# Re-interleaving the last phase: routing of the second half, early expert products, weight copies, transposes and an extra PE warm-up, across GpSimd, ScalarE, TensorE and VectorE

A Trainium2 kernel in raw Bass, reviewed for correctness before it was run.

## The reference

~~~python
import numpy as np
import jax
import jax.numpy as jnp
def _softmax(x, axis=-1):
    return jax.nn.softmax(x, axis=axis)
def _gelu(x):
    return jax.nn.gelu(x, approximate=True)
def _silu(x):
    return jax.nn.silu(x)
def _sigmoid(x):
    return jax.nn.sigmoid(x)
def _layernorm(x, axis=-1, eps=1e-05):
    m = jnp.mean(x, axis=axis, keepdims=True)
    v = jnp.var(x, axis=axis, keepdims=True)
    return (x - m) / jnp.sqrt(v + eps)
def _scatter_add(tgt, idx, src, axis=0):
    return tgt.at[idx].add(src)
def _segment_sum(src, seg, n):
    return jax.ops.segment_sum(src, seg, n)
kernel_name = 'mk_metaformer_d1_conv_nhwc128_r4_08b6ea'
def setup_inputs(seed: int=0):
    np.random.seed(seed)
    _w = jnp.asarray
    def _rec_inputs():
        import jax
        import jax.numpy as jnp
        _gk = jax.random.key(seed)
        x = -0.000125 + 0.9999 * jax.random.normal(jax.random.fold_in(_gk, 1), (1, 128, 128, 32), jnp.float32)
        return x
    x = _rec_inputs()
    def _L0_conv_setup():
        import jax, jax.numpy as jnp
        import numpy as np
        D_PAIR = 32
        C = 32
        LN_EPS = 1e-05
        def _layernorm(x, w, b):
            m = jnp.mean(x, axis=-1, keepdims=True)
            v = jnp.var(x, axis=-1, keepdims=True)
            return (x - m) * jax.lax.rsqrt(v + LN_EPS) * w + b
        key = jax.random.key(seed)
        ks = jax.random.split(key, 12)
        B, N = (1, 128)
        Z_raw = jax.random.normal(ks[0], (B, N, N, D_PAIR), dtype=jnp.float32)
        Z_mask_row = jnp.ones((B, N, N), dtype=jnp.float32)
        s = 1.0 / np.sqrt(D_PAIR)
        return {'Z_raw': Z_raw, 'Z_mask_row': Z_mask_row, 'ln1_w': jnp.ones((D_PAIR,), jnp.float32), 'ln1_b': jnp.zeros((D_PAIR,), jnp.float32), 'lrp_w': jax.random.normal(ks[1], (2 * C, D_PAIR), jnp.float32) * s, 'lrp_b': jnp.zeros((2 * C,), jnp.float32), 'gate_w': jax.random.normal(ks[2], (2 * C, D_PAIR), jnp.float32) * (0.02 * s), 'gate_b': jnp.ones((2 * C,), jnp.float32), 'og_w': jax.random.normal(ks[3], (D_PAIR, D_PAIR), jnp.float32) * (0.02 * s), 'og_b': jnp.ones((D_PAIR,), jnp.float32), 'ln2_w': jnp.ones((C,), jnp.float32), 'ln2_b': jnp.zeros((C,), jnp.float32), 'op_w': jax.random.normal(ks[4], (D_PAIR, D_PAIR), jnp.float32) * (0.02 * s), 'out_bias': jnp.zeros((D_PAIR,), jnp.float32)}
    _L0_conv_all = _L0_conv_setup()
    _L0_conv_in = {k: v for k, v in _L0_conv_all.items() if k in ('Z_mask_row', 'ln1_w', 'ln1_b', 'lrp_w', 'lrp_b', 'gate_w', 'gate_b', 'og_w', 'og_b', 'ln2_w', 'ln2_b', 'op_w', 'out_bias')}
    del _L0_conv_all
    def _L0_ffn_setup():
        import jax, jax.numpy as jnp
        import numpy as np
        B, N, D, C, E, K = (8, 2048, 32, 32, 8, 2)
        key = jax.random.key(seed)
        k0, k1, k2 = jax.random.split(key, 3)
        x = jax.random.normal(k0, (B, N, D), dtype=jnp.float32)
        router_w = jax.random.normal(k1, (D, E), dtype=jnp.float32) * 0.05
        router_b = jnp.zeros((E,), dtype=jnp.float32)
        expert_w = jax.random.normal(k2, (E, D, C), dtype=jnp.float32) * (1.0 / np.sqrt(D))
        expert_b = jnp.zeros((E, C), dtype=jnp.float32)
        return {'x': x, 'router_w': router_w, 'router_b': router_b, 'expert_w': expert_w, 'expert_b': expert_b}
    _L0_ffn_all = _L0_ffn_setup()
    _L0_ffn_in = {k: v for k, v in _L0_ffn_all.items() if k in ('router_w', 'router_b', 'expert_w', 'expert_b')}
    del _L0_ffn_all
    return {'x': x, 'L0_conv_Z_mask_row': _L0_conv_in['Z_mask_row'], 'L0_conv_ln1_w': _L0_conv_in['ln1_w'], 'L0_conv_ln1_b': _L0_conv_in['ln1_b'], 'L0_conv_lrp_w': _L0_conv_in['lrp_w'], 'L0_conv_lrp_b': _L0_conv_in['lrp_b'], 'L0_conv_gate_w': _L0_conv_in['gate_w'], 'L0_conv_gate_b': _L0_conv_in['gate_b'], 'L0_conv_og_w': _L0_conv_in['og_w'], 'L0_conv_og_b': _L0_conv_in['og_b'], 'L0_conv_ln2_w': _L0_conv_in['ln2_w'], 'L0_conv_ln2_b': _L0_conv_in['ln2_b'], 'L0_conv_op_w': _L0_conv_in['op_w'], 'L0_conv_out_bias': _L0_conv_in['out_bias'], 'L0_ffn_router_w': _L0_ffn_in['router_w'], 'L0_ffn_router_b': _L0_ffn_in['router_b'], 'L0_ffn_expert_w': _L0_ffn_in['expert_w'], 'L0_ffn_expert_b': _L0_ffn_in['expert_b']}
def reference(x, L0_conv_Z_mask_row, L0_conv_ln1_w, L0_conv_ln1_b, L0_conv_lrp_w, L0_conv_lrp_b, L0_conv_gate_w, L0_conv_gate_b, L0_conv_og_w, L0_conv_og_b, L0_conv_ln2_w, L0_conv_ln2_b, L0_conv_op_w, L0_conv_out_bias, L0_ffn_router_w, L0_ffn_router_b, L0_ffn_expert_w, L0_ffn_expert_b):
    import jax
    import jax.numpy as jnp
    def _L0_conv_ref(Z_raw, Z_mask_row, ln1_w, ln1_b, lrp_w, lrp_b, gate_w, gate_b, og_w, og_b, ln2_w, ln2_b, op_w, out_bias):
        import jax, jax.numpy as jnp
        import numpy as np
        D_PAIR = 32
        C = 32
        LN_EPS = 1e-05
        def _layernorm(x, w, b):
            m = jnp.mean(x, axis=-1, keepdims=True)
            v = jnp.var(x, axis=-1, keepdims=True)
            return (x - m) * jax.lax.rsqrt(v + LN_EPS) * w + b
        z = _layernorm(Z_raw, ln1_w, ln1_b)
        g = jax.nn.sigmoid(z @ gate_w.T + gate_b)
        proj = (z @ lrp_w.T + lrp_b) * Z_mask_row[..., None] * g
        left, right = jnp.split(proj, 2, axis=-1)
        tri = jnp.einsum('bikc,bjkc->bijc', left, right)
        go = jax.nn.sigmoid(tri @ og_w.T + og_b)
        z2 = _layernorm(tri, ln2_w, ln2_b) @ op_w.T
        return tri + go * (z2 + out_bias)
    def _L0_ffn_ref(x, router_w, router_b, expert_w, expert_b):
        import jax, jax.numpy as jnp
        import numpy as np
        B, N, D, C, E, K = (8, 2048, 32, 32, 8, 2)
        router_probs = jax.nn.softmax(x @ router_w + router_b, axis=-1)
        top_p, top_i = jax.lax.top_k(router_probs, K)
        top_p = top_p / jnp.sum(top_p, axis=-1, keepdims=True)
        expert_out = jnp.einsum('bnd,edc->bnec', x, expert_w) + expert_b
        gathered = jnp.take_along_axis(expert_out, top_i[..., None], axis=2)
        return jnp.einsum('bnk,bnkc->bnc', top_p, gathered)
    def _gn(v, G=32, eps=1e-05):
        B_, H_, W_, C_ = v.shape
        g = v.reshape(B_, H_, W_, G, C_ // G)
        m = jnp.mean(g, axis=(1, 2, 4), keepdims=True)
        s = jnp.var(g, axis=(1, 2, 4), keepdims=True)
        return ((g - m) / jnp.sqrt(s + eps)).reshape(v.shape)
    def _ln_c(v, eps=1e-06):
        m = jnp.mean(v, axis=-1, keepdims=True)
        s = jnp.var(v, axis=-1, keepdims=True)
        return (v - m) / jnp.sqrt(s + eps)
    def _ln_t(v, eps=1e-05):
        m = jnp.mean(v, axis=-1, keepdims=True)
        s = jnp.var(v, axis=-1, keepdims=True)
        return (v - m) / jnp.sqrt(s + eps)
    def _to_tokens(v):
        B_, H_, W_, C_ = v.shape
        return v.reshape(B_, H_ * W_, C_)
    def _from_tokens(t, like):
        return t.reshape(like.shape)
    x = x + _L0_conv_ref(_ln_c(x), L0_conv_Z_mask_row, L0_conv_ln1_w, L0_conv_ln1_b, L0_conv_lrp_w, L0_conv_lrp_b, L0_conv_gate_w, L0_conv_gate_b, L0_conv_og_w, L0_conv_og_b, L0_conv_ln2_w, L0_conv_ln2_b, L0_conv_op_w, L0_conv_out_bias)
    t = _to_tokens(x)
    t = t + _L0_ffn_ref(_ln_t(t), L0_ffn_router_w, L0_ffn_router_b, L0_ffn_expert_w, L0_ffn_expert_b)
    x = _from_tokens(t, x)
    return x
_drawn_inputs = setup_inputs
def setup_inputs(seed=0):
    import zlib
    import numpy as np
    out = dict(_drawn_inputs(seed))
    spreads = {'L0_conv_Z_mask_row': (1.0, 0.2),
     'L0_conv_ln1_w': (1.0, 0.2),
     'L0_conv_ln1_b': (0.0, 0.1),
     'L0_conv_lrp_b': (0.0, 0.1),
     'L0_conv_gate_b': (1.0, 0.2),
     'L0_conv_og_b': (1.0, 0.6),
     'L0_conv_ln2_w': (1.0, 0.6),
     'L0_conv_ln2_b': (0.0, 2.0),
     'L0_conv_out_bias': (0.0, 0.592),
     'L0_ffn_router_b': (0.0, 0.1),
     'L0_ffn_expert_b': (0.0, 0.8)}
    factors = {'L0_conv_gate_w': 5.398, 'L0_conv_og_w': 22.866, 'L0_conv_op_w': 8.0}
    for name, (base, spread) in spreads.items():
        noise = np.random.default_rng([zlib.crc32(name.encode()), seed]).standard_normal(out[name].shape)
        drawn = base * np.exp(spread * noise) if base else spread * noise
        out[name] = jnp.asarray(drawn.astype(out[name].dtype))
    for name, factor in factors.items():
        out[name] = (out[name] * factor).astype(out[name].dtype)
    return out
~~~

## The kernel before

This version passed the check below.

Parts that the change does not touch are left out, as marked.

~~~python
from contextlib import ExitStack
import concourse.bass as bass
from concourse import mybir
P = 128
N = 128
C = 32
E = 8
R = P // C
F1 = 4 * C
G = 8
JG = N // G
W = JG * C
CH = JG // R
WARM = 11
PARTS = 3
KW = R * PARTS * E
PIECES = [(0, 1), (1, 1), (2, 1), (3, 1), (4, 2), (6, 2)]
ROOTED = 4
GUESS = 0x5F3759DF - (1 << 22) - (1 << 31)
ITERATIONS = 3
LN_C_EPS = 1e-6
LN_EPS = 1e-5
ALU = mybir.AluOpType
ACT = mybir.ActivationFunctionType
# ... lines 25 to 27 left out
AX_X = mybir.AxisListType.X
EARLY = [("w1", R * F1), ("b1", F1), ("ln1_w", 1), ("ln1_b", 1), ("centre", P), ("mean", P), ("ident", P)]
LATE = [("mask", N), ("w4", R * 2 * C), ("router", R * E), ("expert", 2 * C), ("expert_b", 2 * C), ("ln2_w", 1), ("ln2_b", 1),
# ... lines 31 to 37 left out
def bass_metaformer(nc, x_k, x_i, early, late, out):
    ecol, EW = columns(EARLY)
    lcol, LW = columns(LATE)
    with ExitStack() as ctx:
        def sb(name, width, dt=F32):
            return ctx.enter_context(nc.sbuf_tensor(name, [P, width], dt))
        def sem(name):
            return ctx.enter_context(nc.semaphore(name))
        def grid(ap, inner=C):
            return ap.rearrange("p (j c) -> p j c", c=inner)
        ps = ctx.enter_context(nc.psum_tensor("ps", [P, 8, 512], F32))
# ... lines 49 to 64 left out
        nmean, ssum, std, rstd = (stats[:, n * N:(n + 1) * N] for n in range(4))
        ones_b = sb("ones_b", P, BF16)
        warm = sb("warm", W, BF16)
        lnb = sb("lnb", P)
        lnb2 = sb("lnb2", P)
# ... lines 70 to 97 left out
        s_late = sem("late_loaded")
        s_xk = [sem(f"xk_loaded{n}") for n in range(len(PIECES))]
        s_xi = sem("xi_loaded")
        s_ones = sem("ones_ready")
# ... lines 102 to 104 left out
        s_sum = sem("sum_ready")
        s_cent = [sem(f"centred{n}") for n in range(len(PIECES))]
        s_sq = sem("squares_ready")
        s_var = sem("variance_ready")
# ... lines 109 to 159 left out
        s_pick2 = [sem(f"second_picked{n}") for n in range(2)]
        s_w2 = [sem(f"second_weighed{n}") for n in range(2)]
        block = ctx.enter_context(nc.Block())
        SPREAD = [2, 3, 6, 7]
        def prod(slot, n):
            return (tri, triF)[slot][:, n * W:(n + 1) * W]
        POOL_N = [0, 4]
        VECTOR_N = [n for n in range(2 * R) if n not in POOL_N]
        VECTOR_UP_TO = [sum(n <= 2 * r + 1 for n in VECTOR_N) for r in range(R)]
        POOL_UP_TO = [sum(n <= 2 * r + 1 for n in POOL_N) for r in range(R)]
# ... lines 170 to 175 left out
        TURNS = [("x", 0), ("x", 1), ("x", 2), ("x", 3), ("w", 0), ("w", 1), ("w", 2), ("w", 3),
                 ("x", 4), ("x", 5), ("x", 6), ("x", 7), ("w", 4), ("w", 5), ("w", 6), ("w", 7)]
        def turns_up_to(kind, g):
            return TURNS.index((kind, g)) + 1
        def w3part(n, part):
            return w3[:, :].rearrange("p (h j n e) -> p h j n e", h=2, n=PARTS, e=E)[:, n, :, part, :]
# ... lines 182 to 187 left out
        def groups(eng, body):
            body(0, 0)
            body(1, 1)
            with eng.Fori(1, G // 2) as turn:
                body(turn * 2, 0)
                body(turn * 2 + 1, 1)
        def ahead(eng, first, then):
            first(0, 0)
            first(1, 1)
            then(0, 0)
            first(2, 0)
            then(1, 1)
            with eng.Fori(1, G // 2 - 1) as turn:
                first(turn * 2 + 1, 1)
                then(turn * 2, 0)
                first(turn * 2 + 2, 0)
                then(turn * 2 + 1, 1)
            first(G - 1, 1)
            then(G - 2, 0)
            then(G - 1, 1)
        def between(eng, start, before, first, after):
            start()
            with eng.Fori(1, G // 2 - 1) as turn:
                for n in range(2):
                    before(turn * 2 + n, n)
                    first(turn * 2 + (n + 1), 1 - n)
                    after(turn * 2 + n, n)
            before(G - 2, 0)
            first(G - 1, 1)
            after(G - 2, 0)
            before(G - 1, 1)
            after(G - 1, 1)
        HN = N // 2
# ... lines 221 to 232 left out
        def _(sp):
            for n in range(len(PIECES)):
                sp.dma_start(piece(xk, n, C), piece(x_k, n, C)).then_inc(s_xk[n], 16)
                if n == 0:
# ... lines 237 to 239 left out
            for g in range(0, G, 2):
                sp.wait_ge(s_turns, turns_up_to("x", g + 1))
                for r in range(R):
                    if g >= 4:
                        sp.wait_ge(s_pr, len(VECTOR_N) * (g - 3) + VECTOR_UP_TO[r])
                        sp.wait_ge(s_pp, len(POOL_N) * (g - 3) + POOL_UP_TO[r])
                    to = xrep(g, r, groups=2)
                    for e in range(R):
# ... lines 248 to 255 left out
        def _(pool):
            pool.memset(ones_b[:, :], 1.0).then_inc(s_ones, 1)
            pool.memset(warm[:, :], 1.0).then_inc(s_ones, 1)
            def centred(n):
                pool.wait_ge(s_mean, n)
# ... lines 261 to 278 left out
            pool.tensor_copy(lnb2[:, :], lcp("ln2_b").broadcast_to([P, P])).then_inc(s_p2, 1)
            with pool.Fori(1, G // 2) as turn:
                for n in range(2):
                    for p in range(2):
                        masked(turn * 2 + n, n, p)
            pool.wait_ge(s_xi, 16)
            pool.wait_ge(s_trs, 4)
            pool.wait_ge(s_trd, 4)
            def residual(g, slot):
                pool.tensor_tensor(xi[:, bass.ds(g * W, W)], xi[:, bass.ds(g * W, W)],
                                   tri[:, bass.ds(g * W, W)], ALU.add).then_inc(s_res, 1)
            groups(pool, residual)
            def shifted(g, slot):
                pool.wait_ge(s_u1, g + 1)
                v = grid(sq[:, slot * W:(slot + 1) * W])
                pool.tensor_tensor(v, v, cb[:, :].unsqueeze(1).broadcast_to([P, JG, C]), ALU.add)\
                    .then_inc(s_u2, 1)
            groups(pool, shifted)
            def rank(n, at):
                v = grid(tk[at][:, n * HN * E:(n + 1) * HN * E], E)
                pool.wait_ge(s_cand[n], at // 2 + 1)
                pool.tensor_tensor(v, v, lcp("prio").unsqueeze(1).broadcast_to([P, HN, E]),
                                   ALU.mult).then_inc(s_rank[n], 1)
            def xhat(g):
                v = grid(x1c[:, g * W:(g + 1) * W])
                pool.tensor_tensor(v, v, rstd[:, g * JG:(g + 1) * JG].unsqueeze(2).broadcast_to([P, JG, C]),
                                   ALU.mult).then_inc(s_xh, 1)
            def second_weighed(n):
                v = grid(tk[2][:, n * HN * E:(n + 1) * HN * E], E)
                pool.wait_ge(s_pick2[n], 1)
                pool.wait_ge(s_prob[n], 1)
                pool.tensor_tensor(v, v, pair[:, 2 * N + n * HN:2 * N + (n + 1) * HN].unsqueeze(2)
                                   .broadcast_to([P, HN, E]), ALU.mult).then_inc(s_w2[n], 1)
            pool.wait_ge(s_rstd, 1)
            xhat(0)
            xhat(1)
            rank(0, 0)
            xhat(2)
            rank(0, 2)
            xhat(3)
            second_weighed(0)
            pool.wait_ge(s_rstd, 2)
            xhat(4)
            xhat(5)
            rank(1, 0)
            xhat(6)
            rank(1, 2)
            xhat(7)
            second_weighed(1)
            for g in range(G):
                wait(pool, s_y, g - 1)
                for a, n in enumerate(POOL_N):
                    pool.wait_ge(s_wc, len(POOL_N) * g + (a + 1))
                    pool.wait_ge(s_xr[g // 2 % 2][n // 2], replicated(g))
                    pool.tensor_tensor(prod(g % 2, n), wcopy[:, a * W:(a + 1) * W], xrep(g, n // 2),
                                       ALU.mult).then_inc(s_pp, 1)
        @block.scalar
        def _(act):
            def square_piece(n):
                act.wait_ge(s_cent[n], 1)
                act.activation(squares(n), piece(xk, n, C), ACT.Square).then_inc(s_sq, 1)
            def root_piece(n):
                act.wait_ge(s_var, n + 1)
                act.activation(piece(std, n), piece(ssum, n), ACT.Sqrt).then_inc(s_std, 1)
            def evacuate(g, slot):
                act.wait_ge(s_tp, g + 1)
                act.activation(fring[:, slot * W:(slot + 1) * W], ps[:, 4 * slot, :], ACT.Copy, bias=1.0).then_inc(s_xT, 1)
            act.wait_ge(s_ones, 1)
            act.activation(pair[:, 0:1], ones_b[:, 0:1], ACT.Sqrt)
            square_piece(0)
            act.wait_ge(s_early, 16)
            act.activation(w1in[:, :], ecp("w1"), ACT.Identity, scale=ecp("ln1_w")).then_inc(s_lnb, 1)
            act.activation(lnb[:, :], ecp("mean"), ACT.Identity, scale=ecp("ln1_b")).then_inc(s_lnb, 1)
            root_piece(0)
            square_piece(1)
            evacuate(0, 0)
            square_piece(2)
            root_piece(1)
            square_piece(3)
            root_piece(2)
            def gate(p):
                def body(g, slot):
                    act.wait_ge(s_proj, 2 * g + (p + 1))
                    act.activation(grid(gates[:, (2 * slot + p) * W:(2 * slot + p + 1) * W], 2 * C),
                                   half(slot, p)[:, :, 0:2 * C], ACT.Sigmoid).then_inc(s_gate, 1)
                return body
            def start():
                evacuate(1, 1)
                root_piece(3)
                gate(0)(0, 0)
                gate(1)(0, 0)
                gate(0)(1, 1)
                evacuate(2, 0)
                square_piece(4)
                gate(1)(1, 1)
                square_piece(5)
            between(act, start, gate(0), evacuate, gate(1))
            for b in range(0, 8, 2):
                act.wait_ge(s_tri, b + 1)
                act.activation(grid(tri[:, :])[:, :, 4 * b:4 * b + 4].rearrange("p j c -> p c j"),
                               ps[:, b, :].rearrange("p (c j) -> p c j", c=4), ACT.Copy).then_inc(s_trs, 1)
            def triF_copy(g, slot):
                act.wait_ge(s_t4, g + 1)
                act.activation(triF[:, bass.ds(g * W, W)], ps[:, slot, :], ACT.Copy).then_inc(s_f4, 1)
            def square4(g, slot):
# ... lines 384 to 416 left out
                lo, hi = n * HN, (n + 1) * HN
                act.wait_ge(s_diff[n], 1)
                act.activation(pair[:, 2 * N + lo:2 * N + hi], pair[:, N + lo:N + hi], ACT.Sigmoid)\
                   .then_inc(s_prob[n], 1)
                act.activation(pair[:, 3 * N + lo:3 * N + hi], pair[:, N + lo:N + hi], ACT.Sigmoid,
                               scale=-1.0).then_inc(s_prob[n], 1)
            def round_part(n, part):
                act.wait_ge(s_rem[n], part + 1)
                act.activation(w3part(n, part), grid(tk[0][:, n * HN * E:(n + 1) * HN * E], E),
                               ACT.Copy).then_inc(s_part[n], 1)
            def turn_copy(kind, g):
                t = turns_up_to(kind, g)
                act.wait_ge(s_turned, t)
                bank = ps[:, (t - 1) % 2, :]
                if kind == "w":
                    act.activation(w3F[0:KW, g * W:(g + 1) * W], bank[0:KW, 0:W // 2].bitcast(BF16),
                                   ACT.Copy).then_inc(s_turns, 1)
                    return
                if g >= 4:
                    for r in range(R):
                        act.wait_ge(s_xr[g // 2 % 2][r], replicated(g - 4))
                act.activation(xF[:, g % 4 * W:(g % 4 + 1) * W], bank, ACT.Copy, bias=1.0).then_inc(s_turns, 1)
            def weights_copy(g, a):
                act.wait_ge(s_wb, 8 * g + (POOL_N[a] + 1))
                wait(act, s_pp, len(POOL_N) * g + (a + 1 - len(POOL_N)))
                act.activation(wcopy[:, a * W:(a + 1) * W], ps[:, SPREAD[POOL_N[a] % 4], :], ACT.Copy).then_inc(s_wc, 1)
            def result(g, slot):
                act.wait_ge(s_bk, g + 1)
                act.activation(result_T[:, bass.ds(g * W, W)], ps[:, 4 + slot, :], ACT.Copy).then_inc(s_o, 1)
            def step(g, slot):
                for a in range(len(POOL_N)):
                    weights_copy(g, a)
                result(g - 2, slot)
            turn_copy("x", 0)
            turn_copy("x", 1)
            probabilities(0)
            turn_copy("x", 2)
            turn_copy("x", 3)
            for part in range(PARTS):
                round_part(0, part)
            turn_copy("w", 0)
            turn_copy("w", 1)
            probabilities(1)
            weights_copy(0, 0)
            turn_copy("w", 2)
            turn_copy("w", 3)
            for a in range(1, len(POOL_N)):
                weights_copy(0, a)
            round_part(1, 0)
            weights_copy(1, 0)
            round_part(1, 1)
            for a in range(1, len(POOL_N)):
                weights_copy(1, a)
            round_part(1, 2)
            for kind, g in TURNS[turns_up_to("w", 3):turns_up_to("w", 5)]:
                turn_copy(kind, g)
            step(2, 0)
            turn_copy("w", 6)
            turn_copy("w", 7)
            step(3, 1)
            with act.Fori(2, G // 2) as turn:
                for n in range(2):
                    step(turn * 2 + n, n)
            result(G - 2, 0)
            result(G - 1, 1)
        @block.tensor
        def _(pe):
            pe.wait_ge(s_ones, 2)
            for n in range(WARM):
                pe.matmul(ps[:, 6, :], ones_b[:, :], warm[:, :], start=True, stop=True)
            pe.wait_ge(s_lnb, 2)
            pe.matmul(ps[:, 7, :], lnb[:, :], ecp("w1"), start=True, stop=False)
            pe.matmul(ps[:, 7, :], centre, w1in[:, :], start=False, stop=True).then_inc(s_brow, 1)
            def turn_x(g, slot):
                pe.wait_ge(s_xs, g + 1)
                wait(pe, s_lr, 2 * g - 3)
                for q in range(CH):
                    t = pe.transpose(ps[:, 4 * slot, q * P:(q + 1) * P],
                                     ering[:, slot * W + q * P:slot * W + (q + 1) * P], ident)
                t.then_inc(s_tp, 1)
            def project(p):
                def body(g, slot):
                    if p == 0:
                        pe.wait_ge(s_xT, g + 1)
                    else:
                        wait(pe, s_lr, 2 * g - 2)
                    for q in range(2 * p, 2 * p + 2):
                        m = pe.matmul(ps[:, 4 * slot + q, :], fring[:, slot * W + q * P:slot * W + (q + 1) * P],
                                      w1[:, :], start=True, stop=True)
                    m.then_inc(s_proj, 1)
                return body
            def start():
                turn_x(0, 0)
                pe.wait_ge(s_w1, 1)
                project(0)(0, 0)
                turn_x(1, 1)
                project(1)(0, 0)
                project(0)(1, 1)
                project(1)(1, 1)
                turn_x(2, 0)
            between(pe, start, project(0), turn_x, project(1))
            pe.wait_ge(s_p2, 2)
            pe.wait_ge(s_lr, 2 * G - 2)
            pe.matmul(ps[:, 3, 0:R * 2 * C], lnb2[:, :], lcp("w4"), start=True, stop=True).then_inc(s_brow, 1)
            pe.matmul(ps[:, 3, R * 2 * C:2 * R * 2 * C], centre, w4in[:, :], start=True, stop=True).then_inc(s_brow, 1)
            pe.matmul(ps[:, 2, 0:R * E], centre, lcp("router"), start=True, stop=True).then_inc(s_brow, 1)
            pe.matmul(ps[:, 2, R * E:R * E + 2 * C], centre, lcp("expert"), start=True, stop=True).then_inc(s_brow, 1)
            pe.wait_ge(s_lr, 2 * G)
            for c in range(C):
                if c == 8:
                    pe.wait_ge(s_w4, 1)
                m = pe.matmul(ps[:, c // 4, (c % 4) * N:(c % 4 + 1) * N], lr[:, c * N:(c + 1) * N],
                              lr[:, (C + c) * N:(C + c + 1) * N], start=True, stop=True)
                if c % 4 == 3:
                    m.then_inc(s_tri, 1)
# ... lines 532 to 535 left out
            def centre_tri(g):
# ... lines 537 to 539 left out
                for q in range(CH):
                    m = pe.matmul(ps[:, 2 + g % 2, q * P:(q + 1) * P], triF[:, g * W + q * P:g * W + (q + 1) * P],
                                  centre, start=True, stop=True)
                m.then_inc(s_c4, 1)
            pe.wait_ge(s_trs, 4)
# ... lines 545 to 552 left out
            def gate_update(g):
# ... lines 554 to 558 left out
                for q in range(CH):
                    chunk = triF[:, g * W + q * P:g * W + (q + 1) * P]
                    cols = slice(q * P, (q + 1) * P)
                    pe.matmul(ps[:, 4 + 2 * (g % 2), cols], chunk, w4[:, 0:P], start=True, stop=False)
                    pe.matmul(ps[:, 4 + 2 * (g % 2), cols], ones_b[:, :], bias4[:, :], start=False, stop=True)
                    m = pe.matmul(ps[:, 5 + 2 * (g % 2), cols], chunk, w4[:, P:2 * P], start=True, stop=True)
                m.then_inc(s_go, 1)
            def turn_x1(g):
# ... lines 567 to 570 left out
            def centre_x1(g):
# ... lines 572 to 575 left out
                for q in range(CH):
                    m = pe.matmul(ps[:, 2 + q // 2, (q % 2) * R * (C + E):(q % 2 + 1) * R * (C + E)],
                                  x1F[:, g * W + q * P:g * W + (q + 1) * P], rcm[:, :], start=True, stop=True)
                m.then_inc(s_c5, 1)
            for t in range(G + X1_LAG + 1):
# ... lines 581 to 586 left out
                if t > X1_LAG:
                    centre_x1(t - X1_LAG - 1)
            def turn_to_F(kind, g):
                t = turns_up_to(kind, g)
                wait(pe, s_turns, t - 2)
                if kind == "x":
                    pe.wait_ge(s_xh, g + 1)
                else:
                    pe.wait_ge(s_part[g // (G // 2)], PARTS)
                bank = ps[:, (t - 1) % 2, :]
                for q in range(CH):
                    if kind == "x":
                        m = pe.transpose(bank[:, q * P:(q + 1) * P], x1c[:, g * W + q * P:g * W + (q + 1) * P], ident)
                    else:
                        n = g * CH + q
                        m = pe.transpose(bank[0:KW, q * P // 2:(q + 1) * P // 2].bitcast(BF16),
                                         w3[:, n * KW:(n + 1) * KW], ident_b[:, :])
                m.then_inc(s_turned, 1)
            def used_before(numbers, n):
                if n >= 4:
                    return sum(m <= n - 4 for m in numbers)
                return sum(m <= n + 4 for m in numbers) - len(numbers)
            def spread(g, slot, r):
                for h in range(2):
                    n = 2 * r + h
                    if (n + 4) % 8 in POOL_N:
                        wait(pe, s_wc, len(POOL_N) * g + used_before(POOL_N, n))
                    else:
                        wait(pe, s_pr, len(VECTOR_N) * g + used_before(VECTOR_N, n))
                    pe.matmul(ps[:, SPREAD[n % 4], :], selb[0:KW, n * P:(n + 1) * P],
                              w3F[0:KW, bass.ds(g * W, W)], start=True, stop=True).then_inc(s_wb, 1)
            def sum_experts(g, slot, h):
                if h == 0:
                    wait(pe, s_o, g - 1)
                    pe.wait_ge(s_pr, len(VECTOR_N) * (g + 1))
                    pe.wait_ge(s_pp, len(POOL_N) * (g + 1))
                for r in range(R):
                    m = pe.matmul(ps[C * r:C * r + C, 4 + slot, :], wexp[:, h * C:(h + 1) * C],
                                  prod(slot, 2 * r + h), start=(h == 0), stop=(h == 1))
                if h == 1:
                    m.then_inc(s_y, 1)
            def turn_back(g, slot):
                pe.wait_ge(s_yf, g + 1)
                for q in range(CH):
                    t = pe.transpose(ps[:, 4 + slot, q * P:(q + 1) * P],
                                     yF[:, slot * W + q * P:slot * W + (q + 1) * P], ident)
                t.then_inc(s_bk, 1)
            def step(g, slot, sums, backs):
                spread(g, slot, 0)
                spread(g, slot, 1)
                if sums:
                    sum_experts(g - 1, 1 - slot, 0)
                spread(g, slot, 2)
                if sums:
                    sum_experts(g - 1, 1 - slot, 1)
                spread(g, slot, 3)
                if backs:
                    turn_back(g - 2, slot)
            for kind, g in TURNS[:turns_up_to("w", 1)]:
                turn_to_F(kind, g)
            pe.wait_ge(s_turns, turns_up_to("w", 0))
            pe.wait_ge(s_q5, G)
            step(0, 0, False, False)
            turn_to_F("w", 2)
            turn_to_F("w", 3)
            pe.wait_ge(s_turns, turns_up_to("w", 1))
            step(1, 1, True, False)
            for kind, g in TURNS[turns_up_to("w", 3):turns_up_to("w", 5)]:
                turn_to_F(kind, g)
            pe.wait_ge(s_turns, turns_up_to("w", 3))
            step(2, 0, True, True)
            turn_to_F("w", 6)
            turn_to_F("w", 7)
            step(3, 1, True, True)
            pe.wait_ge(s_turns, len(TURNS))
            with pe.Fori(2, G // 2) as turn:
                for n in range(2):
                    step(turn * 2 + n, n, True, True)
            turn_back(G - 2, 0)
            sum_experts(G - 1, 1, 0)
            sum_experts(G - 1, 1, 1)
            turn_back(G - 1, 1)
        @block.vector
        def _(dve):
            steps = [0]
            def link(ins):
                steps[0] += 1
                ins.then_inc(s_dve, 1)
                dve.wait_ge(s_dve, steps[0])
            last = [0, 0]
            def after(n):
                dve.wait_ge(s_dve, last[n])
            def mark(n, ins):
                steps[0] += 1
                ins.then_inc(s_dve, 1)
                last[n] = steps[0]
            def over(small, n, inner):
                return small.unsqueeze(2).broadcast_to([P, n, inner])
            def split_selected(value, other, part, to):
                sel = lcp("part")
                link(dve.tensor_copy(part, value))
                link(dve.tensor_scalar(other, part, sel[:, 0:1], None, ALU.mult))
                link(dve.tensor_tensor(value, value, part, ALU.subtract))
                link(dve.tensor_copy(part, value))
                link(dve.scalar_tensor_tensor(out=other, in0=part, scalar=sel[:, 1:2], in1=other,
                                              op0=ALU.mult, op1=ALU.add))
                link(dve.tensor_tensor(value, value, part, ALU.subtract))
                link(dve.tensor_copy(part, value))
                link(dve.scalar_tensor_tensor(out=to, in0=part, scalar=sel[:, 2:3], in1=other,
                                              op0=ALU.mult, op1=ALU.add))
            def sum_piece(n):
                dve.wait_ge(s_xk[n], 16)
                link(dve.tensor_reduce(piece(ssum, n), grid(piece(xk, n, C)), AX_X, ALU.add))
                if n == 0:
                    v = grid(piece(xk, 0, C))
                    dve.scalar_tensor_tensor(out=v, in0=per_token(ssum, 0), scalar=-1.0 / C, in1=v,
                                             op0=ALU.mult, op1=ALU.add).then_inc(s_cent[0], 1)
                else:
                    dve.tensor_scalar(piece(nmean, n), piece(ssum, n), -1.0 / C, None, ALU.mult).then_inc(s_mean, 1)
            def sum_squares(n):
                dve.wait_ge(s_sq, n + 1)
                dve.tensor_reduce(piece(ssum, n), grid(squares(n)), AX_X, ALU.add).then_inc(s_sum, 1)
# ... lines 709 to 865 left out
            def each(tile, n):
                return grid(of(tile, n), E)
            best, gap, p2, p1 = (pair[:, n * N:(n + 1) * N] for n in range(4))
            top = ssum
            first, rest, second = tk
            def scale_logits(n):
                dve.wait_ge(s_rstd, n + 1)
                mark(n, dve.tensor_tensor(each(logit, n), each(logit, n), over(half_of(rstd, n), HN, E), ALU.mult))
            def bias_logits(n):
                after(n)
                mark(n, dve.tensor_tensor(each(logit, n), each(logit, n),
                                          lcp("router_b").unsqueeze(1).broadcast_to([P, HN, E]), ALU.add))
            def largest(values, to, n):
                after(n)
                mark(n, dve.tensor_reduce(of(to, n, 1), each(values, n), AX_X, ALU.max))
            def candidates(values, value, to, n):
                after(n)
                dve.tensor_tensor(each(to, n), each(values, n), over(of(value, n, 1), HN, E),
                                  ALU.is_equal).then_inc(s_cand[n], 1)
            def top_rank(to, n, count):
                dve.wait_ge(s_rank[n], count)
                mark(n, dve.tensor_reduce(of(top, n, 1), each(to, n), AX_X, ALU.max))
            def pick_first(n):
                after(n)
                mark(n, dve.tensor_tensor(each(first, n), each(first, n), over(of(top, n, 1), HN, E), ALU.is_equal))
            def pick_second(n):
                after(n)
                dve.tensor_tensor(each(second, n), each(second, n), over(of(top, n, 1), HN, E),
                                  ALU.is_equal).then_inc(s_pick2[n], 1)
            def without_first(n):
                after(n)
                mark(n, dve.scalar_tensor_tensor(out=of(rest, n), in0=of(first, n), scalar=-1e30, in1=of(logit, n),
                                                 op0=ALU.mult, op1=ALU.add))
            def difference(n):
                dve.wait_ge(s_cand[n], 2)
                dve.tensor_tensor(of(gap, n, 1), of(gap, n, 1), of(best, n, 1), ALU.subtract).then_inc(s_diff[n], 1)
            def weigh_first(n):
                dve.wait_ge(s_prob[n], 2)
                mark(n, dve.tensor_tensor(each(first, n), each(first, n), over(of(p1, n, 1), HN, E), ALU.mult))
            def add_second(n):
                after(n)
                dve.wait_ge(s_w2[n], 1)
                dve.tensor_tensor(of(first, n), of(first, n), of(second, n), ALU.add).then_inc(s_rem[n], 1)
            def remainder(n, part):
                dve.wait_ge(s_part[n], part + 1)
                dve.tensor_tensor(each(first, n), each(first, n), w3part(n, part), ALU.subtract).then_inc(s_rem[n], 1)
            def product(g, n):
                if n == VECTOR_N[0]:
                    wait(dve, s_y, g - 1)
                dve.wait_ge(s_xr[g // 2 % 2][n // 2], replicated(g))
# ... lines 916 to 924 left out
                    refine_half(1)
                if X1_LAG + 1 < t < G:
                    sums5(t - X1_LAG - 2)
                if t == G - 1:
                    half_variance(0)
                    half_guess(0)
                    refine_a(0)
                    refine_b(0)
                    refine_c(0)
                    refine_a(0)
                    refine_b(0)
            refine_c(0)
            refine_a(0)
            sums5(G - 4)
            refine_b(0)
            refine_c(0, final=True)
            scale_logits(0)
            sums5(G - 3)
            bias_logits(0)
            largest(logit, best, 0)
            candidates(logit, best, first, 0)
            sums5(G - 2)
            top_rank(first, 0, 1)
            pick_first(0)
            without_first(0)
            sums5(G - 1)
            largest(rest, gap, 0)
            half_variance(1)
            candidates(rest, gap, second, 0)
            half_guess(1)
            difference(0)
            for k in range(ITERATIONS):
                refine_a(1)
                if k == 0:
                    top_rank(second, 0, 2)
                if k == 1:
                    pick_second(0)
                refine_b(1)
                if k == 2:
                    weigh_first(0)
                refine_c(1, final=(k == ITERATIONS - 1))
            add_second(0)
            scale_logits(1)
            bias_logits(1)
            remainder(0, 0)
            largest(logit, best, 1)
            candidates(logit, best, first, 1)
            remainder(0, 1)
            top_rank(first, 1, 1)
            pick_first(1)
            without_first(1)
            largest(rest, gap, 1)
            candidates(rest, gap, second, 1)
            difference(1)
            product(0, VECTOR_N[0])
            product(0, VECTOR_N[1])
            top_rank(second, 1, 2)
            product(0, VECTOR_N[2])
            pick_second(1)
            product(0, VECTOR_N[3])
            weigh_first(1)
            product(0, VECTOR_N[4])
            add_second(1)
            product(0, VECTOR_N[5])
            product(1, VECTOR_N[0])
            remainder(1, 0)
            product(1, VECTOR_N[1])
            product(1, VECTOR_N[2])
            remainder(1, 1)
            for n in VECTOR_N[3:]:
                product(1, n)
            def add_x1(g, slot):
                dve.wait_ge(s_y, g + 1)
                wait(dve, s_bk, g - 1)
                dve.tensor_tensor(yF[:, slot * W:(slot + 1) * W], ps[:, 4 + slot, :],
                                  x1F[:, bass.ds(g * W, W)], ALU.add).then_inc(s_yf, 1)
            for g in range(2, G):
                add_x1(g - 2, g % 2)
                for n in VECTOR_N:
                    product(g, n)
            add_x1(G - 2, 0)
            add_x1(G - 1, 1)
_OUT = ((1, N, N, C), "float32")
def kernel(**inputs):
    import numpy as _np
    import concourse.bacc as _bacc
    from concourse import mybir as _mybir
    from concourse.bass_utils import run_bass_kernel_spmd as _run
    a = {k.replace("L0_conv_", "").replace("L0_ffn_", ""): _np.asarray(v) for k, v in inputs.items()}
    f32 = a["x"].dtype
    def blocks(m):
        out = _np.zeros((R, m.shape[0], R, m.shape[1]), f32)
        for r in range(R):
            out[r, :, r, :] = m
        return out.reshape(R * m.shape[0], R * m.shape[1])
    def rows(v, times=1):
        return _np.tile(v, times)[None, :].repeat(P, axis=0)
    def column(v):
        return _np.tile(v, R)[:, None]
    ident = _np.eye(P, dtype=f32)
    centre = blocks(_np.eye(C, dtype=f32) - _np.full((C, C), 1.0 / C, f32))
    part = _np.eye(P, PARTS, dtype=f32)
    sel = _np.zeros((R, PARTS, E, R, 2, R, C), f32)
    for r in range(R):
        for e in range(E):
            sel[r, :, e, r, e // R, e % R, :] = 1.0
    sel = _np.concatenate([sel.reshape(KW, -1), _np.zeros((P - KW, 2 * R * P), f32)])
    prio = rows(_np.arange(E, 0, -1).astype(f32))
    fields = {
        "w1": blocks(_np.concatenate([a["gate_w"].T, a["lrp_w"].T], axis=1)),
        "b1": rows(_np.concatenate([a["gate_b"], a["lrp_b"]])),
        "ln1_w": column(a["ln1_w"]), "ln1_b": column(a["ln1_b"]), "part": part, "ident": ident,
        "centre": centre, "mean": blocks(_np.full((C, C), 1.0 / C, f32)),
        "mask": a["Z_mask_row"][0].T,
        "w4": _np.concatenate([blocks(a["og_w"].T), blocks(a["op_w"].T)], axis=1),
        "router": blocks(a["router_w"]),
        "expert": a["expert_w"].reshape(2, R * C, C).transpose(1, 0, 2).reshape(P, 2 * C),
        "expert_b": a["expert_b"].reshape(2, R, 1, C).repeat(C, axis=2).transpose(1, 2, 0, 3).reshape(P, 2 * C),
        "ln2_w": column(a["ln2_w"]), "ln2_b": column(a["ln2_b"]),
        "og_b": rows(a["og_b"], R), "out_b": rows(a["out_bias"]), "router_b": rows(a["router_b"]),
        "sel": sel, "prio": prio,
    }
    x = a["x"][0]
    arrays = {
        "in_x_k": _np.ascontiguousarray(x.transpose(1, 0, 2)).reshape(N, N * C),
# ... lines 1050 to 1054 left out
    args = [nc.dram_tensor(n, v.shape, _mybir.dt.from_np(v.dtype), kind="ExternalInput").ap()
            for n, v in arrays.items()]
    out = nc.dram_tensor("out_0", (N, N * C), _mybir.dt.from_np(_np.dtype(_OUT[1])), kind="ExternalOutput").ap()
# ... lines 1058 to 1061 left out
~~~

## The change

The change overlaps more of the second half's top-2 selection with the expert products of groups 0 to 2, so that VectorE no longer runs the routing chain through `difference(1)` before its first product. GpSimd takes its group 0 products before it weighs the second pick. ScalarE copies the weights of groups 1 and 2 earlier, and TensorE moves the `x` and `w` transposes around steps 2 and 3 to match. A second burst of warm-up matmuls keeps the PE clock up while the first weights are being rounded.

~~~diff
--- before.py
+++ after.py
@@ -323,16 +323,19 @@
             rank(1, 0)
             xhat(6)
             rank(1, 2)
             xhat(7)
-            second_weighed(1)
-            for g in range(G):
+            def products(g):
                 wait(pool, s_y, g - 1)
                 for a, n in enumerate(POOL_N):
                     pool.wait_ge(s_wc, len(POOL_N) * g + (a + 1))
                     pool.wait_ge(s_xr[g // 2 % 2][n // 2], replicated(g))
                     pool.tensor_tensor(prod(g % 2, n), wcopy[:, a * W:(a + 1) * W], xrep(g, n // 2),
                                        ALU.mult).then_inc(s_pp, 1)
+            products(0)
+            second_weighed(1)
+            for g in range(1, G):
+                products(g)
         @block.scalar
         def _(act):
             def square_piece(n):
                 act.wait_ge(s_cent[n], 1)
@@ -461,20 +464,24 @@
             turn_copy("w", 2)
             turn_copy("w", 3)
             for a in range(1, len(POOL_N)):
                 weights_copy(0, a)
+            for a in range(len(POOL_N)):
+                weights_copy(1, a)
             round_part(1, 0)
-            weights_copy(1, 0)
+            turn_copy("x", 4)
+            turn_copy("x", 5)
+            weights_copy(2, 0)
             round_part(1, 1)
             for a in range(1, len(POOL_N)):
-                weights_copy(1, a)
+                weights_copy(2, a)
             round_part(1, 2)
-            for kind, g in TURNS[turns_up_to("w", 3):turns_up_to("w", 5)]:
+            result(0, 0)
+            for kind, g in TURNS[turns_up_to("x", 5):turns_up_to("w", 5)]:
                 turn_copy(kind, g)
-            step(2, 0)
+            step(3, 1)
             turn_copy("w", 6)
             turn_copy("w", 7)
-            step(3, 1)
             with act.Fori(2, G // 2) as turn:
                 for n in range(2):
                     step(turn * 2 + n, n)
             result(G - 2, 0)
@@ -641,24 +648,30 @@
                     sum_experts(g - 1, 1 - slot, 1)
                 spread(g, slot, 3)
                 if backs:
                     turn_back(g - 2, slot)
-            for kind, g in TURNS[:turns_up_to("w", 1)]:
+            for kind, g in TURNS[:turns_up_to("x", 3)]:
                 turn_to_F(kind, g)
+            for n in range(WARM):
+                pe.matmul(ps[:, 6, :], ones_b[:, :], warm[:, :], start=True, stop=True)
+            turn_to_F("w", 0)
+            turn_to_F("w", 1)
             pe.wait_ge(s_turns, turns_up_to("w", 0))
             pe.wait_ge(s_q5, G)
             step(0, 0, False, False)
             turn_to_F("w", 2)
             turn_to_F("w", 3)
             pe.wait_ge(s_turns, turns_up_to("w", 1))
             step(1, 1, True, False)
-            for kind, g in TURNS[turns_up_to("w", 3):turns_up_to("w", 5)]:
-                turn_to_F(kind, g)
+            turn_to_F("x", 4)
+            turn_to_F("x", 5)
             pe.wait_ge(s_turns, turns_up_to("w", 3))
             step(2, 0, True, True)
+            for kind, g in TURNS[turns_up_to("x", 5):turns_up_to("w", 5)]:
+                turn_to_F(kind, g)
+            step(3, 1, True, True)
             turn_to_F("w", 6)
             turn_to_F("w", 7)
-            step(3, 1, True, True)
             pe.wait_ge(s_turns, len(TURNS))
             with pe.Fori(2, G // 2) as turn:
                 for n in range(2):
                     step(turn * 2 + n, n, True, True)
@@ -969,37 +982,44 @@
             remainder(0, 0)
             largest(logit, best, 1)
             candidates(logit, best, first, 1)
             remainder(0, 1)
-            top_rank(first, 1, 1)
-            pick_first(1)
-            without_first(1)
-            largest(rest, gap, 1)
-            candidates(rest, gap, second, 1)
-            difference(1)
-            product(0, VECTOR_N[0])
-            product(0, VECTOR_N[1])
-            top_rank(second, 1, 2)
-            product(0, VECTOR_N[2])
-            pick_second(1)
-            product(0, VECTOR_N[3])
-            weigh_first(1)
-            product(0, VECTOR_N[4])
-            add_second(1)
-            product(0, VECTOR_N[5])
-            product(1, VECTOR_N[0])
-            remainder(1, 0)
-            product(1, VECTOR_N[1])
-            product(1, VECTOR_N[2])
-            remainder(1, 1)
-            for n in VECTOR_N[3:]:
-                product(1, n)
             def add_x1(g, slot):
                 dve.wait_ge(s_y, g + 1)
                 wait(dve, s_bk, g - 1)
                 dve.tensor_tensor(yF[:, slot * W:(slot + 1) * W], ps[:, 4 + slot, :],
                                   x1F[:, bass.ds(g * W, W)], ALU.add).then_inc(s_yf, 1)
-            for g in range(2, G):
+            top_rank(first, 1, 1)
+            pick_first(1)
+            product(0, VECTOR_N[0])
+            without_first(1)
+            product(0, VECTOR_N[1])
+            largest(rest, gap, 1)
+            product(0, VECTOR_N[2])
+            candidates(rest, gap, second, 1)
+            product(0, VECTOR_N[3])
+            difference(1)
+            product(0, VECTOR_N[4])
+            product(0, VECTOR_N[5])
+            top_rank(second, 1, 2)
+            product(1, VECTOR_N[0])
+            pick_second(1)
+            product(1, VECTOR_N[1])
+            product(1, VECTOR_N[2])
+            weigh_first(1)
+            product(1, VECTOR_N[3])
+            product(1, VECTOR_N[4])
+            add_second(1)
+            product(1, VECTOR_N[5])
+            add_x1(0, 0)
+            product(2, VECTOR_N[0])
+            remainder(1, 0)
+            product(2, VECTOR_N[1])
+            product(2, VECTOR_N[2])
+            remainder(1, 1)
+            for n in VECTOR_N[3:]:
+                product(2, n)
+            for g in range(3, G):
                 add_x1(g - 2, g % 2)
                 for n in VECTOR_N:
                     product(g, n)
             add_x1(G - 2, 0)
~~~

## The check

The check is the build for the chip, then a run in the instruction-level simulator with its race detector on. The run must end, and the outputs must be finite and agree with the reference within bounds. The ways it can end:

A. it passes
B. a data race: two accesses to the same memory (SBUF, PSUM or DRAM) that nothing orders, a PSUM bank conflict among them
C. a semaphore race: a wait that different increments can meet, or an increment or clear that is not ordered with a wait and can change what the wait sees
D. deadlock or hang: instructions wait on each other for ever, whether the build finds the cycle, the simulator stops, or the run times out
E. NaN or inf turns up in an output or on the way
F. wrong values: finite, but they differ from the reference by more than the check allows
G. a read of memory that was never written or still holds another tile's data, or an access out of bounds
H. the build refuses the kernel: no space, an operand or instruction that the hardware rules do not allow, or a check of the builder such as low-precision accumulation
I. the chip stops the program with an error

## The review, before the run

**Engine order against semaphores (highest risk).** All five instruction streams are in order, so moving work on one engine must agree with the fixed order on the others. Here `VECTOR_N = [1, 2, 3, 5, 6, 7]` and `POOL_N = [0, 4]`.

ScalarE, in lines the change leaves alone, runs `turn_copy("w", 1)`, `probabilities(1)`, `weights_copy(0, 0)`. The probabilities begin with `act.wait_ge(s_diff[n], 1)`. So the first increment of `s_wc` comes only after `s_diff[1]` is raised.

`s_diff[1]` is raised only by `difference(1)` on VectorE. Before, that call preceded every product. Now the order is products 1, 2 and 3 of group 0, `candidates(rest, gap, second, 1)`, `product(0, VECTOR_N[3])`, `difference(1)`. `VECTOR_N[3]` is 5.

Product (0, 5) needs the sixth spread of group 0, so `s_wb >= 6`. That wait is in lines not shown, but the data requires it, because n=5 reuses bank `SPREAD[1]` = 3 after n=1.

TensorE issues spreads in order, and n=4 comes first. `(4 + 4) % 8 = 0` is in `POOL_N`, so it takes `wait(pe, s_wc, len(POOL_N) * g + used_before(POOL_N, n))`. With g=0 and n=4, `used_before` counts m <= 0 in [0, 4], which is 1. TensorE therefore stops at `s_wc >= 1` with `s_wb` at 4.

The cycle is:
- VectorE at product (0, 5) waits for `s_wb >= 6`.
- TensorE at spread n=4 waits for `s_wc >= 1`.
- ScalarE in `probabilities(1)` waits for `s_diff[1] >= 1`.
- VectorE has not issued `difference(1)`.

No other instruction raises `s_wc` or `s_diff[1]`. Products 1, 2 and 3 need only spreads 0 to 3, which have no effective wait, so execution does reach this point. GpSimd then also stands in `products(0)`, at `s_wc >= 1`.

**Other order changes, checked on their own.**
- `TURNS` order is kept on both engines. TensorE runs x0–x3, w0–w3, x4, x5, then `TURNS[10:14]` = x6, x7, w4, w5, then w6, w7. ScalarE copies in the same sequence, so banks 0 and 1 still alternate under `wait(pe, s_turns, t - 2)`.
- Products stay in group order on VectorE, so the `s_pr` thresholds used by the DMA queue and the spreads keep their meaning.
- `result(0, 0)` is pulled out of `step(2, 0)`, and `step(3, 1)` gives `result(1, 1)`. The results still run 0 to 7, and `s_o` is unchanged.
- `weights_copy` keeps its order (0,0), (0,1), (1,0), (1,1), (2,0), (2,1), then group 3. `wcopy` reuse is still guarded by `wait(act, s_pp, ...)`.
- `second_weighed(1)` after `products(0)` delays only `add_second(1)`, which now sits near the end of group 1.
- `add_x1(0, 0)` comes after product (1, 7). It needs `s_y >= 1`, which step 1 supplies from group 0 products plus `s_pr >= 7` and `s_wc >= 3`, so it closes no cycle.

**Warm-up matmuls.** They write bank 6 and carry no wait. The last earlier reader is the gate of group 7. TensorE has already passed `centre_x1(7)`, whose input x1 depends on that gate, so the order is transitive. The next writer of bank 6 is the n=2 spread on the same engine with `start=True`. `ones_b` and `warm` are named buffers filled at the start.

**Memory and numerics.** `prod` slots, `xrep`, `xF` and `yF` keep their earlier guards. No shape, dtype or arithmetic changes.

**Least trusted place:** `product(0, VECTOR_N[3])` before `difference(1)`, against the unchanged `probabilities(1)` before `weights_copy(0, 0)`. Moving either one would break the cycle.

A 3%, B 2%, C 1%, D 91%, E 0.5%, F 1%, G 0.5%, H 0.5%, I 0.5%

Forecast: D.

## The result

The version deadlocked.

~~~text
DeadlockException: Deadlock detected!
simulate(): machine quiescent with 21 timeline(s) still parked — deadlock:
  core 0 I-1292: parked on DeviceAcquire { device: Engine { engine: PE, component: WAIT_STAGE }, role: OTHER, parts: DeviceParts { mask: 65535, mode: 0 } }
  core 0 I-1292: parked on SemWait { wait: SyncWait { sync_type: semaphore, id: 178, ant_name: Some("spread_weights_copied"), wait_mode: sem_ge_imm, wait_value: Some(1), wait_reg: None }, receive_overhead_ns: 29 }
  core 0 I-1294: parked on DeviceAcquire { device: Engine { engine: PE, component: WAIT_STAGE }, role: OTHER, parts: DeviceParts { mask: 65535, mode: 0 } }
  core 0 I-1296: parked on DeviceAcquire { device: Engine { engine: PE, component: WAIT_STAGE }, role: OTHER, parts: DeviceParts { mask: 65535, mode: 0 } }
  core 0 I-1298: parked on DeviceAcquire { device: Engine { engine: PE, component: WAIT_STAGE }, role: OTHER, parts: DeviceParts { mask: 65535, mode: 0 } }
  core 0 I-1300: parked on DeviceAcquire { device: Engine { engine: PE, component: WAIT_STAGE }, role: OTHER, parts: DeviceParts { mask: 65535, mode: 0 } }
  core 0 I-2039: parked on SemWait { wait: SyncWait { sync_type: semaphore, id: 180, ant_name: Some("weights_spread"), wait_mode: sem_ge_imm, wait_value: Some(6), wait_reg: None }, receive_overhead_ns: 7 }
  core 0 I-2041: parked on DeviceAcquire { device: Engine { engine: DVE, component: WAIT_STAGE }, role: OTHER, parts: DeviceParts { mask: 65535, mode: 0 } }
  core 0 I-2043: parked on DeviceAcquire { device: Engine { engine: DVE, component: WAIT_STAGE }, role: OTHER, parts: DeviceParts { mask: 65535, mode: 0 } }
  core 0 I-344: parked on SemWait { wait: SyncWait { sync_type: semaphore, id: 178, ant_name: Some("spread_weights_copied"), wait_mode: sem_ge_imm, wait_value: Some(1), wait_reg: None }, receive_overhead_ns: 8 }
  core 0 I-655: parked on SemWait { wait: SyncWait { sync_type: semaphore, id: 160, ant_name: Some("logit_difference_ready1"), wait_mode: sem_ge_imm, wait_value: Some(1), wait_reg: None }, receive_overhead_ns: 8 }
  core 0 I-656: parked on DeviceAcquire { device: Engine { engine: Activation, component: WAIT_STAGE }, role: OTHER, parts: DeviceParts { mask: 65535, mode: 0 } }
  core 0 I-658: parked on DeviceAcquire { device: Engine { engine: Activation, component: WAIT_STAGE }, role: OTHER, parts: DeviceParts { mask: 65535, mode: 0 } }
  core 0 I-660: parked on DeviceAcquire { device: Engine { engine: Activation, component: WAIT_STAGE }, role: OTHER, parts: DeviceParts { mask: 65535, mode: 0 } }
[cut]
~~~

## The repair

A later version passed the same check. Against the failing version:

~~~diff
--- before.py
+++ after.py
@@ -453,20 +453,20 @@
             turn_copy("x", 0)
             turn_copy("x", 1)
             probabilities(0)
             turn_copy("x", 2)
             turn_copy("x", 3)
             for part in range(PARTS):
                 round_part(0, part)
             turn_copy("w", 0)
             turn_copy("w", 1)
+            weights_copy(0, 0)
             probabilities(1)
-            weights_copy(0, 0)
             turn_copy("w", 2)
             turn_copy("w", 3)
             for a in range(1, len(POOL_N)):
                 weights_copy(0, a)
             for a in range(len(POOL_N)):
                 weights_copy(1, a)
             round_part(1, 0)
             turn_copy("x", 4)
             turn_copy("x", 5)
~~~

## Why

**Fault.** The new VectorE order puts a product that needs the sixth spread of group 0 ahead of the call that lets ScalarE make the first weights copy.

Three lines matter, each in its own engine's order:

- VectorE: `product(0, VECTOR_N[3])` now stands before `difference(1)`. With `VECTOR_N = [1, 2, 3, 5, 6, 7]` that product is n=5.
- ScalarE: `probabilities(1)` stands before `weights_copy(0, 0)`. The change left these two lines alone.
- TensorE: in `step(0, 0, False, False)` the spread for n=4 stands before the one for n=5.

**Events.** TensorE issues spreads 0 to 3 of group 0, so four increments of `s_wb` can arrive, and VectorE can run products 1, 2 and 3.

At n=4, `(n + 4) % 8` is 0, which is in `POOL_N`. TensorE therefore waits for `s_wc` at 2·0 + `used_before(POOL_N, 4)` = 1. Only `weights_copy` is shown to raise `s_wc`, and its first call comes after `probabilities(1)`.

ScalarE stands in `probabilities(1)` at `act.wait_ge(s_diff[n], 1)`. `difference(1)` raises that semaphore, and VectorE reaches it only after product (0, 5). That product waits for `s_wb` at 6, and the sixth spread stands behind n=4 on TensorE. The cycle is closed.

**The message.** It shows these waits:

- `I-1292`, with PE's wait stage in a neighbouring row of the same number, waits for `spread_weights_copied` at 1. Among the spreads, only g=0, n=4 gives that threshold.
- `I-2039` waits for `weights_spread` at 6, which is 8·0 + (5 + 1) if `product` counts as `weights_copy` does. A wait for group 1 would be above 8.
- `I-655`, followed by rows for `engine: Activation`, waits for `logit_difference_ready1` at 1.
- `I-344` waits for `spread_weights_copied` at 1. This fits GpSimd in `products(0)`, which waits there too but is not part of the cycle.

Before the change, `difference(1)` preceded every product, so the same ScalarE order did no harm.

**Repair.** It moves one line: `weights_copy(0, 0)` now stands before `probabilities(1)`. Its own wait is `s_wb` at 8·0 + 1, met by the spread n=0. TensorE may issue that spread once `s_turns` reaches 5, that is after `turn_copy("w", 0)`, which ScalarE has already issued, and once `s_q5` reaches G, a wait that the failing run had passed by the time it stood at spread n=4. Its `s_pp` threshold is 0 + 1 − 2 = −1, which cannot hold it.

So `s_wc` reaches 1 without `difference(1)`. Spread n=4 goes. Spread n=5 needs `s_pr` at 1, which product (0, 1) has given. `s_wb` reaches 6, product (0, 5) runs, then `difference(1)`, then `probabilities(1)`. The move removes a dependency from the cycle, so it cures the fault rather than silencing the check.

The repair left the following in place, and the repaired version passed with them: the second warm-up burst, the moved `turn_to_F` and `turn_copy` calls, the early copies for groups 1 and 2, `result(0, 0)`, `products(0)` before `second_weighed(1)`, and `add_x1(0, 0)`. None of them caused this deadlock.

Putting `difference(1)` before `product(0, VECTOR_N[3])` would by the same count also open the cycle; not run.

**Not settled.** The wait inside `product` on `s_wb`, the `wait` helper and the lines that name these three semaphores are left out above. The pairing of semaphore names with variables rests on thresholds and roles. The message is cut, so some of the 21 parked timelines are not seen.

## On a chip

Yes: the cycle lies in the kernel's own waits and in each engine's program order, so the chip would hang as well and the run would end in a timeout (not run). The Trainium skill, "Debugging Trainium Hangs", lists an unsatisfiable set of semaphore waits among the causes of kernel hangs.

## The review in hindsight

The review forecast D and named the cycle that the run reported. The step that decided it was to read the ScalarE lines the change did not touch: `probabilities(1)` before `weights_copy(0, 0)` makes the first `s_wc` depend on `difference(1)`. It then evaluated `used_before(POOL_N, 4)` to 1 for g=0, so spread n=4 was seen to stop with `s_wb` at 4.

The wait inside `product` was not visible. The review inferred `s_wb >= 6` from the reuse of bank `SPREAD[1]` and said so; the tool shows a wait of 6 on `weights_spread`.

It also placed GpSimd at `s_wc >= 1` outside the cycle, which agrees with `I-344`. Of the two moves it said would break the cycle, moving `weights_copy(0, 0)` up is the repair shown.

The other order changes it closed are all kept in the version that passed. No real flaw is seen.

## What to carry to other kernels

When work is moved earlier on one in-order engine, list what now stands behind it and who waits for that, including lines on other engines that the change does not touch. Evaluate the wait thresholds of the first trip with real numbers and follow each to the instruction that raises the semaphore. Look especially for a producer queued behind a wait for the very chain it feeds: here one copy, already placed after an unrelated wait on ScalarE, became part of a cycle through TensorE and VectorE once VectorE's order changed.
